# A change to a kernel

A Trainium2 kernel in raw Bass. Each change is traced through the code before it is run; then its result is given, and at the end why.

## The inputs

From the reference program:

~~~python
kernel_name = 'mk_sandwich_d1_jaxref_r4_fd27de'
_drawn_inputs = setup_inputs
def setup_inputs(seed: int=0):
    np.random.seed(seed)
    _w = jnp.asarray
    def _L0_attn_setup():
        import jax, jax.numpy as jnp
        import numpy as np
        key = jax.random.key(seed)
        k1, k2, k3 = jax.random.split(key, 3)
        B, L, D = (8, 1024, 256)
        s = 1.0 / np.sqrt(D)
        return {'x': jax.random.normal(k1, (B, L, D), dtype=jnp.float32), 'Wg': jax.random.normal(k2, (D, D), dtype=jnp.float32) * s, 'bg': jnp.zeros((D,), dtype=jnp.float32), 'Wo': jax.random.normal(k3, (D, D), dtype=jnp.float32) * s, 'bo': jnp.zeros((D,), dtype=jnp.float32)}
    _L0_attn_in = _L0_attn_setup()
    def _L0_ffn_setup():
        import jax, jax.numpy as jnp
        import numpy as np
        E = 8
        C = 320
        D = 256
        H = 1024
        B, S = (4, 512)
        key = jax.random.key(seed)
        ks = jax.random.split(key, 12)
        sc = 0.02
        return {'input': jax.random.normal(ks[0], (B, S, D), jnp.float32), 'router_w': jax.random.normal(ks[1], (D, E), jnp.float32) * sc, 'router_b': jnp.zeros((E,), jnp.float32), 'w1': jax.random.normal(ks[2], (E, D, H), jnp.float32) * sc, 'b1': jnp.zeros((E, H), jnp.float32), 'w2': jax.random.normal(ks[3], (E, H, D), jnp.float32) * sc, 'b2': jnp.zeros((E, D), jnp.float32), 'ow1': jax.random.normal(ks[4], (D, H), jnp.float32) * sc, 'ob1': jnp.zeros((H,), jnp.float32), 'ow2': jax.random.normal(ks[5], (H, D), jnp.float32) * sc, 'ob2': jnp.zeros((D,), jnp.float32)}
    _L0_ffn_in = _L0_ffn_setup()
    _d = {'L0_attn_x': _L0_attn_in['x'], 'L0_attn_Wg': _L0_attn_in['Wg'], 'L0_attn_bg': _L0_attn_in['bg'], 'L0_attn_Wo': _L0_attn_in['Wo'], 'L0_attn_bo': _L0_attn_in['bo'], 'L0_ffn_router_w': _L0_ffn_in['router_w'], 'L0_ffn_router_b': _L0_ffn_in['router_b'], 'L0_ffn_w1': _L0_ffn_in['w1'], 'L0_ffn_b1': _L0_ffn_in['b1'], 'L0_ffn_w2': _L0_ffn_in['w2'], 'L0_ffn_b2': _L0_ffn_in['b2'], 'L0_ffn_ow1': _L0_ffn_in['ow1'], 'L0_ffn_ob1': _L0_ffn_in['ob1'], 'L0_ffn_ow2': _L0_ffn_in['ow2'], 'L0_ffn_ob2': _L0_ffn_in['ob2']}
    _x0 = _d['L0_attn_x']
    _d['L0_attn_x'] = jax.random.normal(jax.random.fold_in(jax.random.key(seed), 1), (16, 1024, 256), dtype=_x0.dtype)
    del _x0
    return _d
def setup_inputs(seed=0):
    import zlib
    import numpy as np
    out = dict(_drawn_inputs(seed))
    spreads = {'L0_attn_bg': (0.0, 0.1),
     'L0_attn_bo': (0.0, 0.1),
     'L0_ffn_router_b': (0.0, 0.1),
     'L0_ffn_b1': (0.0, 0.1),
     'L0_ffn_b2': (0.0, 0.1),
     'L0_ffn_ob1': (0.0, 0.1),
     'L0_ffn_ob2': (0.0, 0.1)}
    factors = {}
    for name, (base, spread) in spreads.items():
        noise = np.random.default_rng([zlib.crc32(name.encode()), seed]).standard_normal(out[name].shape)
        drawn = base * np.exp(spread * noise) if base else spread * noise
        out[name] = jnp.asarray(drawn.astype(out[name].dtype))
    for name, factor in factors.items():
        out[name] = (out[name] * factor).astype(out[name].dtype)
    return out
~~~

## The kernel

This version passes the check below. Parts that the changes do not touch are left out, as marked.

~~~python
from contextlib import ExitStack
import concourse.bass as bass
from concourse import mybir
ALU = mybir.AluOpType
ACT = mybir.ActivationFunctionType
F32 = mybir.dt.float32
F32R = mybir.dt.float32r
BF16 = mybir.dt.bfloat16
I32 = mybir.dt.int32
AX_X = mybir.AxisListType.X
P = 128
D = 256
DC = D // P
H = 1024
HC = H // P
E = 8
C = 320
TG = 4
GT = TG * P
ROW = D + 3
PITCH = 260
# ... lines 22 to 27 stand in the diff
def grp(i, u, k):
    return i + (u + k) // 2, (u + k) % 2
def cnt(g, n, k):
    return g[0] * (2 * n) + (g[1] * n + k)
def landed(g, n=1):
# ... lines 33 to 38 stand in the diff
    B, L, _ = x.shape
    N = B * L
    NG = N // GT
    assert L == 2 * GT and Wg.shape == (D, D) and w1.shape == (E, D, H)
    out_rows = out.rearrange("b l d -> (b l) d")
    with ExitStack() as ctx:
        def sb(name, shape, dt=F32):
            return ctx.enter_context(nc.sbuf_tensor(name, shape, dt))
        def sem(name):
            return ctx.enter_context(nc.semaphore(name))
        def sems(name):
            return [sem(f"{name}{v}") for v in range(2)]
        xbuf = nc.dram_tensor("xbuf", [E * C, ROW], F32).ap()
        st = [sb(f"st{k}", [P, TG, 6]) for k in range(4)]
        stage = sb("stage", [P, 2, 2048])
        WgT = [sb(f"WgT_{p}", [P, DC, D], F32R) for p in ("hi", "lo")]
        WoT = [sb(f"WoT_{p}", [P, DC, D], F32R) for p in ("hi", "lo")]
        W1 = [[sb(f"W1_{p}{v}", [P, DC, H], F32R) for p in ("hi", "lo")] for v in range(2)]
        W2 = [[sb(f"W2_{p}{v}", [P, HC, D], F32R) for p in ("hi", "lo")] for v in range(2)]
        bias_rows = sb("bias_rows", [P, P])
        biasT = sb("biasT", [P, P])
        bo_b = sb("bo_b", [P, D])
        ob2_b = sb("ob2_b", [P, D])
        b2_b = sb("b2_b", [P, E, D])
# ... lines 63 to 67 left out
        xin = [sb(f"xin{v}", [P, TG, D]) for v in range(2)]
        xe = [xin[v][:].rearrange("p t d -> p (t d)")[:, 0:ET * PITCH].rearrange("p (t d) -> p t d", d=PITCH)
              for v in range(2)]
        tok = sb("tok", [P, TG, D])
# ... lines 72 to 77 left out
        hst_lo = sb("hst_lo", [P, DC, GT], F32R)
        att = sb("att", [P, TG, D])
        tok2 = sb("tok2", [P, TG, D])
        xfT_hi = sb("xfT_hi", [P, DC, GT], F32R)
        xfT_lo = sb("xfT_lo", [P, DC, GT], F32R)
        hid = [sb(f"hid{v}", [P, GT]) for v in range(2)]
        hid_hi = [sb(f"hid_hi{r}", [P, GT], F32R) for r in range(4)]
        hid_lo = [sb(f"hid_lo{r}", [P, GT], F32R) for r in range(4)]
        late = [W1[0][p][:].rearrange("p c h -> p (c h)") for p in range(2)]
        def hid_of(j, p, tail=False):
# ... lines 88 to 94 stand in the diff
            return buf[:].rearrange("p t d -> p (t d)").rearrange("p (c n) -> p c n", c=DC)
        W_raw = [outt[n][:, DC:2 * DC, :] for n in range(2)]
        xn_raw = [by_feature(ysb), by_feature(tok2)]
        xf_raw = by_feature(ysb)
        x1 = [sb(f"x1_{v}", [P, TG, PITCH]) for v in range(2)]
        rw = sb("rw", [P, DC, 2 * E], F32R)
        rw_raw = sb("rw_raw", [P, DC, 2 * E])
        neg_bg = sb("neg_bg", [P, DC])
        rb_b = sb("rb_b", [P, E])
        first = sb("first", [P, E])
# ... lines 105 to 112 left out
        rstd = {k: sb(f"rstd{k}", [P, TG]) for k in (0, 1, 3)}
        nmr = {k: sb(f"nmr{k}", [P, TG]) for k in (0, 1, 3)}
# ... lines 115 to 126 left out
        psT = ctx.enter_context(nc.psum_tensor("psT", [P, DC, GT], F32))
# ... lines 128 to 130 left out
        psA_t = psA[:].rearrange("p a (t d) -> p (a t) d", d=D)
        psY_t = psY[:].rearrange("p a (t d) -> p (a t) d", d=D)
        last_sum = (psY_t[:, 0, :], psA_t[:, 0, :], psY_t[:, 2, :])
        logitsT = psT[0:2 * E, 0, :]
        logits = psT[:, 1, 0:P].rearrange("p (t e) -> p t e", t=TG)
        ranks = psA[:, 1, 0:TG * E].rearrange("p (t e) -> p t e", t=TG)
        s_x_in = sems("s_x_in")
# ... lines 138 to 155 left out
        s_rw_hi = sem("s_rw_hi")
        s_rw_lo = sem("s_rw_lo")
        s_ow_hi = sem("s_ow_hi")
        s_ow_lo = sem("s_ow_lo")
        s_biasT = sem("s_biasT")
        s_st = [sem(f"s_st{k}") for k in range(4)]
        s_ag = [sem(f"s_ag{k}") for k in range(4)]
        s_ve = [sem(f"s_ve{k}") for k in range(4)]
        s_rs = [sem(f"s_rs{k}") for k in range(4)]
        s_nm = [sem(f"s_nm{k}") for k in range(4)]
# ... lines 166 to 171 stand in the diff
        s_keep = sem("s_keep")
        s_ngx = sem("s_ngx")
        s_scan = sem("s_scan")
        s_h_hi = sem("s_h_hi")
        s_h_lo = sem("s_h_lo")
        s_wo = sem("s_wo")
        s_att = sem("s_att")
        s_u = sem("s_u")
        s_x1 = sem("s_x1")
        s_tok2 = sem("s_tok2")
# ... lines 182 to 194 left out
        s_scat = sems("s_scat")
# ... lines 196 to 203 left out
        s_st_out = sems("s_st_out")
        s_we = [sems(f"s_we{m}_") for m in (1, 2)]
        s_we_hi = sem("s_we_hi")
        s_we_lo = sem("s_we_lo")
        s_xe = sems("s_xe")
        s_oidx = sem("s_oidx")
        s_pre = sem("s_pre")
        s_fin = sems("s_fin")
# ... lines 212 to 215 left out
        def stage_w1():
            return stage[:, 0, :].rearrange("p (c h) -> p c h", c=DC)
        def stage_w2():
            return stage[:, 1, :].rearrange("p (c d) -> p c d", c=HC)
        @block.sync
        def _(sp):
            def load(g):
                i, v = g
                sp.dma_start(xin[v][:], x[i, v * GT:(v + 1) * GT, :].rearrange("(t p) d -> p t d", p=P))\
                    .then_inc(s_x_in[v], 16)
# ... lines 226 to 237 left out
            for dst, src in ((bo_b[:], bo), (ob2_b[:], ob2), (rb_b[:], router_b)):
                sp.dma_start(dst, src.partition_broadcast(P)).then_inc(s_w["bcast"], 16)
# ... lines 240 to 247 left out
            def load_w1(e):
                i, v = e
                sp.dma_start(stage_w1(), w1[i * 2 + v].rearrange("(c p) h -> p c h", p=P)).then_inc(s_we[0][v], 16)
            def load_w2(e):
                i, v = e
                sp.dma_start(stage_w2(), w2[i * 2 + v].rearrange("(c p) d -> p c d", p=P)).then_inc(s_we[1][v], 16)
            def store(g):
                i, v = g
                t0 = sure(g)
                sp.wait_ge(s_out, cnt(g, 1, 1))
# ... lines 258 to 295 stand in the diff
                rows = xbuf.rearrange("(e c) w -> e c w", c=C)[ei]
                full = (C // P) * P
                sp.dma_start(xe[v][:, 0:C // P, 0:ROW], rows[0:full].rearrange("(t p) c -> p t c", p=P))\
                    .then_inc(s_xe[v], 16)
                sp.dma_start(xe[v][0:C - full, C // P, 0:ROW], rows[full:C]).then_inc(s_xe[v], 16)
            sp.wait_ge(s_we_hi, 4)
            sp.wait_ge(s_we_lo, 4)
            load_w1((0, 1))
            for v in range(2):
                sp.wait_ge(s_scat[v], landed((NG // 2 - 1, 0), TG))
# ... lines 306 to 309 left out
            load_w2((0, 1))
            def estep(i, u):
# ... lines 312 to 316 left out
                load_w1(far)
# ... lines 318 to 321 left out
                load_w2(far)
            for u in range(2):
                estep(0, u)
            with sp.Fori(1, E // 2 - 1) as i:
# ... lines 326 to 328 left out
        def _(pool):
# ... lines 330 to 339 left out
            pool.memset(zrow[:, D:D + 1], NOWHERE)
            pool.iota(first[:], pattern=[[-1, E]], base=E, channel_multiplier=0, allow_small_or_imprecise_dtypes=True)
            pool.iota(row0[:], pattern=[[C, E]], base=-1, channel_multiplier=0, allow_small_or_imprecise_dtypes=True)
            pool.iota(id_int[:], pattern=[[GT, 2], [P, TG]], base=0, channel_multiplier=1).then_inc(s_const, 1)
            pool.wait_ge(s_const, 1)
            for v in range(2):
                pool.tensor_copy(x1[v][:, :, D:D + 1], id_int[:, v, :].unsqueeze(2)).then_inc(s_id, 1)
            def deviation(k, g, n, extra=0, t0=0):
                pool.wait_ge(s_ve[k], cnt(g, 1, 1) + extra)
                pool.tensor_tensor(rstd[k][:, t0:n], veps[k][:, t0:n], mhalf[:, t0:n], ALU.pow).then_inc(s_rs[k], 1)
                pool.wait_ge(s_rs[k], cnt(g, 1, 1) + extra)
                pool.tensor_tensor(nmr[k][:, t0:n], nmean[k][:, t0:n], rstd[k][:, t0:n], ALU.mult).then_inc(s_nm[k], 1)
            def norm0(g):
# ... lines 353 to 362 stand in the diff
                i, v = g
                pool.wait_ge(s_nm[2], cnt(g, 1, 1))
                pool.wait_ge(s_idx, cnt(g, 1, 1))
                pool.sem_inc(s_held, 1)
                for t in tiles:
                    pool.indirect_dma_start(out=xbuf, out_offset=bass.IndirectOffsetOnAxis(idx[v][:, t:t + 1], 0),
                                            in_=x1[v][:, t, 0:ROW], in_offset=None, bounds_check=E * C - 1,
                                            oob_is_err=False).then_inc(s_scat[v], 16)
            def renumber(g):
                i, v = g
                if live(grp(i, v, -2), NG):
                    pool.wait_ge(s_scat[v], landed(grp(i, v, -2), TG))
                    pool.sem_inc(s_held, 1)
                    pool.tensor_scalar(x1[v][:, :, D:D + 1], x1[v][:, :, D:D + 1], float(2 * GT), None, ALU.add)\
                        .then_inc(s_id, 1)
            def deviation2(g):
                i, v = g
                pool.wait_ge(s_ve[2], cnt(g, 1, 1))
                pool.tensor_tensor(x1[v][:, :, D + 1:D + 2], veps[2][:].unsqueeze(2), mhalf[:].unsqueeze(2), ALU.pow)\
                    .then_inc(s_rs[2], 1)
                pool.wait_ge(s_rs[2], cnt(g, 1, 1))
                pool.tensor_tensor(x1[v][:, :, D + 2:D + 3], nmean[2][:].unsqueeze(2), x1[v][:, :, D + 1:D + 2], ALU.mult)\
                    .then_inc(s_nm[2], 1)
            def norm2(g):
# ... lines 387 to 392 left out
                pool.sem_inc(s_held, 1)
                for t in range(TG):
                    last = pool.tensor_scalar(tok2[:, t, :], x1[v][:, t, 0:D], x1[v][:, t, D + 1:D + 2],
                                              x1[v][:, t, D + 2:D + 3], ALU.mult, ALU.add)
                last.then_inc(s_tok2, 1)
            def state_lo(g):
                i, v = g
                pool.wait_ge(s_wo, cnt(g, 2, 0))
                for c in range(DC):
                    pool.wait_ge(s_h_hi, cnt(g, 2, c + 1))
                    pool.tensor_tensor(hst_lo[:, c, :], hst[v][:, c, :], hst_hi[:, c, :].bitcast(F32), ALU.subtract)\
# ... lines 404 to 415 stand in the diff
                    dispatch(now, range(TG))
                if live(far, NG):
                    state_lo(far)
            def overflow_lo(m, q, beside, n):
                W = (W1, W2)[m]
                for half in range(2):
                    cols = slice(q * 1024 + half * 512, q * 1024 + (half + 1) * 512)
                    hi = W[1][0][:].rearrange("p a b -> p (a b)")[:, cols]
                    dst = W[1][1][:].rearrange("p a b -> p (a b)")[:, cols]
                    pool.wait_ge(s_ow_hi, 2 * m + q + 1)
                    pool.wait_ge(beside, n)
                    pool.tensor_tensor(dst, stage[:, m, cols], hi.bitcast(F32), ALU.subtract).then_inc(s_ow_lo, 1)
            def first_step(now, nxt, far):
                overflow_lo(1, 0, s_att, cnt(nxt, 2, 1))
                deviation(1, nxt, TG)
                norm0(far)
# ... lines 432 to 435 left out
            def second_step(prev, now, nxt, far):
                norm0(far)
                deviation(3, prev, TG, t0=sure(prev))
                deviation(1, nxt, TG)
                renumber(nxt)
                norm2(nxt)
                dispatch(now, range(TG))
                state_lo(far)
            deviation(0, (0, 0), TG)
            deviation(0, (0, 1), TG)
            overflow_lo(0, 0, s_scan, 2)
            deviation(1, (0, 0), TG)
            overflow_lo(0, 1, s_x1, 1)
            deviation2((0, 0))
# ... lines 450 to 460 stand in the diff
                    pool.wait_ge(s_out, cnt(grp(i, v, -2), 1, 1) + NG)
                    pool.wait_ge(s_oidx, cnt(grp(i, v, -2), 1, 1))
                else:
                    pool.wait_ge(s_scat[v], landed((NG // 2 - 1, v), TG))
                    pool.wait_ge(s_out, cnt((NG // 2 - 1, v), 1, 1))
                pool.wait_ge(s_tok2, cnt(e, 1, 1) + NG)
                pool.sem_inc(s_held, 1)
                pool.tensor_copy(x1[v][:, 0:ET, 0:D + 1], xe[v][:, 0:ET, 0:D + 1]).then_inc(s_pre, 1)
            def rows_of(e):
                i, v = e
                pool.wait_ge(s_pre, cnt(e, 1, 1))
                if live(grp(i, v, -2), E):
                    pool.wait_ge(s_fin[v], landed(grp(i, v, -2), ET))
                pool.sem_inc(s_held, 1)
                pool.tensor_copy(oidx[v][:].unsqueeze(2), x1[v][:, 0:ET, D:D + 1]).then_inc(s_oidx, 1)
# ... lines 476 to 480 left out
            def store_rows(e):
# ... lines 482 to 484 left out
                pool.sem_inc(s_held, 1)
                for t in range(ET):
                    store_tile(v, t)
            def last_deviation(t):
                e, c = (E // 2 - 1, 1), slice(t, t + 1)
                pool.wait_ge(s_ve[3], cnt(e, 1, 1) + NG + t)
                pool.tensor_tensor(rstd[3][:, c], veps[3][:, c], mhalf[:, c], ALU.pow).then_inc(s_rs[3], 1)
            def last_store(t):
                pool.wait_ge(s_oidx, cnt((E // 2 - 1, 1), 1, 1))
                pool.wait_ge(s_tail_out, t + 1)
                pool.sem_inc(s_held, 1)
# ... lines 496 to 510 left out
            for v in range(2):
                pool.wait_ge(s_st_out[v], landed((NG // 2 - 1, 0)))
            estep(0, 1)
            with pool.Fori(1, E // 2 - 1) as i:
# ... lines 515 to 525 left out
            for v in range(2):
                pool.wait_ge(s_fin[v], landed((E // 2 - 1, 0), ET))
        @block.scalar
        def _(act):
            act.wait_ge(s_warm, 1)
            act.activation(warm[:], warm[:], ACT.Sigmoid)
            act.sem_inc(s_xn_hi, 2 * DC)
            act.sem_inc(s_h_hi, 2 * DC)
            act.sem_inc(s_xf_hi, DC)
            act.sem_inc(s_hid_hi, HC)
# ... lines 536 to 548 left out
            def norm1(g):
                act.wait_ge(s_nm[1], cnt(g, 1, 1))
                act.wait_ge(s_att, cnt(g, 2, 2))
                for t in range(TG):
                    last = act.activation(att[:, t, :], att[:, t, :], ACT.Identity, bias=nmr[1][:, t:t + 1],
                                          scale=rstd[1][:, t:t + 1])
                last.then_inc(s_u, 1)
            def norm3(g, n, base=0, t0=0):
                act.wait_ge(s_nm[3], cnt(g, 1, 1) + base)
                act.wait_ge(s_y, cnt(g, 2, 2) + 2 * base)
                for t in range(t0, n):
                    last = act.activation(ysb[:, t, :], ysb[:, t, :], ACT.Identity, bias=nmr[3][:, t:t + 1],
                                          scale=rstd[3][:, t:t + 1])
                last.then_inc(s_z, 1)
            def xn_hi(g):
                act.wait_ge(s_gate, cnt(g, 2, 0))
                for c in range(DC):
                    act.wait_ge(s_T0, cnt(g, 2, c + 1))
                    act.activation(xnT_hi[:, c, :], psT[:, c, :], ACT.Copy).then_inc(s_xn_hi, 1)
# ... lines 568 to 579 left out
            def xf_hi(g, n, base=0, turned=psT):
# ... lines 581 to 593 left out
            def weights_hi(e, j):
                i, v = e
                m, q = j // 4, j % 4
                if q == 0:
                    act.wait_ge(s_we[m][v], landed(e))
                dst = (W1, W2)[m][v][0][:].rearrange("p a b -> p (a b)")
                act.activation(dst[:, q * 512:(q + 1) * 512], stage[:, m, q * 512:(q + 1) * 512], ACT.Copy)\
                    .then_inc(s_we_hi, 1)
            def step(i, u):
                now, nxt, far = grp(i, u, 0), grp(i, u, 1), grp(i, u, 2)
                run, up, ahead = live(now, NG), live(nxt, NG), live(far, NG)
                def hidden(js):
                    if run:
                        for j in js:
                            relu(now, j, GT, biasT[:, OB1 + j:OB1 + j + 1], at=sure(now) * P)
                if not up:
                    logits_out(now)
                hidden(range(0, 1))
                if up and run:
                    logits_out(now)
                hidden(range(1, 2))
                norm3(grp(i, u, -1), TG, t0=sure(grp(i, u, -1)))
                hidden(range(2, 4))
                if ahead:
                    xn_hi(far)
                if up:
                    norm1(nxt)
                hidden(range(4, 5))
                if not ahead:
                    for j in range(4 * u, 4 * u + 4):
                        weights_hi((0, 0), j)
                hidden(range(5, 6))
                if ahead:
                    sigmoid(far)
                hidden(range(6, 8))
                if up:
                    xf_hi(nxt, GT)
                if ahead:
                    state_hi(far)
# ... lines 633 to 669 left out
            def overflow_hi(m, q):
                dst = (W1, W2)[m][1][0][:].rearrange("p a b -> p (a b)")
                act.wait_ge(s_w[("ow1", "ow2")[m]], 16)
                act.activation(dst[:, q * 1024:(q + 1) * 1024], stage[:, m, q * 1024:(q + 1) * 1024], ACT.Copy)\
                    .then_inc(s_ow_hi, 1)
            def xn_copy(g, cs):
                for c in cs:
                    act.wait_ge(s_T0, cnt(g, 2, c + 1))
                    act.activation(xn_raw[g[1]][:, c, :], psT[:, c, :], ACT.Copy).then_inc(s_xn_raw, 1)
# ... lines 679 to 682 left out
            def first_norm0(g):
                act.wait_ge(s_nm[0], cnt(g, 1, 1))
                act.wait_ge(s_T0, cnt(g, 2, 0))
                for t in range(TG):
                    last = act.activation(tok[:, t, :], xin[g[1]][:, t, :], ACT.Identity, bias=nmr[0][:, t:t + 1],
                                          scale=rstd[0][:, t:t + 1])
                last.then_inc(s_tok, 1)
# ... lines 690 to 709 left out
            with act.Fori(1, NG // 2 - 1) as i:
                for u in range(2):
                    step(i, u)
            for u in range(2):
                step(NG // 2 - 1, u)
# ... lines 715 to 736 left out
            with act.Fori(1, E // 2 - 1) as i:
# ... lines 738 to 742 left out
        def _(dve):
# ... lines 744 to 748 left out
            dve.sem_inc(s_xn_lo, 2 * DC)
            dve.sem_inc(s_xf_lo, DC)
            dve.sem_inc(s_hid_lo, HC)
            def read_rows(k, src, n, t0=0):
                for t in range(t0, n):
                    last = dve.bn_stats(st[k][:, t, :], src(t))
                last.then_inc(s_st[k], 1)
            def moments(k, g, n, base=0, t0=0):
                dve.wait_ge(s_st[k], cnt(g, 1, 1) + base)
                dve.sem_inc(s_held_v, 1)
                for t in range(t0, n):
                    last = dve.bn_aggr(mv[k][:, t, :], st[k][:, t, :])
                last.then_inc(s_ag[k], 1)
                dve.wait_ge(s_nm[k], cnt(g, 1, 0) + base)
                dve.wait_ge(s_ag[k], cnt(g, 1, 1) + base)
                dve.tensor_scalar(veps[k][:, t0:n].unsqueeze(2), mv[k][:, t0:n, 1:2], EPS, None, ALU.add)
                dve.tensor_scalar(nmean[k][:, t0:n].unsqueeze(2), mv[k][:, t0:n, 0:1], -1.0, None, ALU.mult)\
                    .then_inc(s_ve[k], 1)
            def stats(k, src, g, n, base=0):
                read_rows(k, src, n)
# ... lines 769 to 776 stand in the diff
            def xn_lo(g):
                dve.wait_ge(s_gate, cnt(g, 2, 0))
                for c in range(DC):
                    dve.wait_ge(s_xn_hi, cnt(g, 2, c + 1))
                    dve.tensor_tensor(xnT_lo[:, c, :], psT[:, c, :], xnT_hi[:, c, :].bitcast(F32), ALU.subtract)\
# ... lines 782 to 790 stand in the diff
                    dve.wait_ge(s_h_lo, cnt(grp(i, v, -2), 2, 2))
                for c in cs:
                    gated(g, c)
                    scanned(g, c)
            def gated(g, c):
                dve.wait_ge(s_keep, cnt(g, 2, c + 1))
                dve.scalar_tensor_tensor(out=ngx[:, c, :], in0=keep[:, c, :], scalar=-1.0, in1=psT[:, c, :],
                                         op0=ALU.add, op1=ALU.mult).then_inc(s_ngx, 1)
            def scanned(g, c):
                i, v = g
# ... lines 801 to 806 left out
            def attended(g):
                for a in range(2):
                    dve.wait_ge(s_wo, cnt(g, 2, a + 1))
                    dve.tensor_tensor(att[:, 2 * a:2 * a + 2, :], psA_t[:, 2 * a:2 * a + 2, :],
                                      bo_b[:].unsqueeze(1).to_broadcast([P, 2, D]), ALU.add).then_inc(s_att, 1)
            def stats1(g):
                dve.wait_ge(s_att, cnt(g, 2, 2))
                stats(1, lambda t: att[:, t, :], g, TG)
            def residual1(g):
                i, v = g
# ... lines 817 to 822 stand in the diff
                i, v = g
                dve.wait_ge(s_z, cnt(g, 1, 1))
                if live(grp(i, v, -2), NG):
                    dve.wait_ge(s_st_out[v], landed(grp(i, v, -2)))
                t0 = sure(g)
                dve.tensor_tensor(outt[v][:, t0:TG, :], ysb[:, t0:TG, :], x1[v][:, t0:TG, 0:D], ALU.add)\
                    .then_inc(s_out, 1)
            def read_rows2a(g):
                dve.wait_ge(s_x1, cnt(g, 1, 1))
                read_rows(2, lambda t: x1[g[1]][:, t, 0:D], TG)
            def stats2(g):
                read_rows2a(g)
                moments(2, g, TG)
            def xf_lo(g, n, base=0, turned=psT):
# ... lines 837 to 864 left out
            def place(g):
# ... lines 866 to 880 left out
                if live(grp(i, v, -2), NG):
                    dve.wait_ge(s_scat[v], landed(grp(i, v, -2), TG))
# ... lines 883 to 887 left out
            def result(g, bias, n, base=0, t0=0):
# ... lines 889 to 891 left out
                if t0:
                    dve.tensor_tensor(ysb[:, t0:n, :], psY_t[:, t0:n, :], bias.to_broadcast([P, n - t0, D]), ALU.add)\
                        .then_inc(s_y, 2)
                    return
                for a in range(2):
                    k = min(n - 2 * a, 2)
                    dve.tensor_tensor(ysb[:, 2 * a:2 * a + k, :], psY_t[:, 2 * a:2 * a + k, :],
                                      bias.to_broadcast([P, k, D]), ALU.add).then_inc(s_y, 1)
            def read_rows3(g, n, base=0, t0=0):
                dve.wait_ge(s_y, cnt(g, 2, 2) + 2 * base)
                read_rows(3, lambda t: ysb[:, t, :], n, t0)
            def stats3(g, n, base=0, t0=0):
                read_rows3(g, n, base, t0)
                moments(3, g, n, base, t0)
            def weights_lo(e, j):
# ... lines 907 to 909 left out
                dst = (W1, W2)[m][v][1][:].rearrange("p a b -> p (a b)")[:, q * 512:(q + 1) * 512]
                dve.wait_ge(s_we_hi, cnt(e, 8, j + 1))
                dve.tensor_tensor(dst, stage[:, m, q * 512:(q + 1) * 512], hi.bitcast(F32), ALU.subtract)\
                    .then_inc(s_we_lo, 1)
            def norm2(g, src, n, base=0):
                i, v = g
                if base:
                    dve.wait_ge(s_xe[v], landed(g, 2))
# ... lines 918 to 920 left out
                for t in range(n):
                    last = dve.tensor_scalar(tok2[:, t, :], src[v][:, t, 0:D], src[v][:, t, D + 1:D + 2],
                                             src[v][:, t, D + 2:D + 3], ALU.mult, ALU.add)
                last.then_inc(s_tok2, 1)
            def residual3(e):
# ... lines 926 to 928 left out
                if live(grp(i, v, -2), E):
                    dve.wait_ge(s_fin[v], landed(grp(i, v, -2), ET))
                dve.sem_inc(s_held_v, 1)
                dve.tensor_tensor(outt[v][:, 0:ET, :], ysb[:, 0:ET, :], x1[v][:, 0:ET, 0:D], ALU.add)\
# ... lines 933 to 943 left out
            def last_out(e, t):
# ... lines 945 to 947 left out
                dve.scalar_tensor_tensor(out=outt[v][:, t, :], in0=ysb[:, t, :], scalar=rstd[3][:, t:t + 1],
                                         in1=x1[v][:, t, 0:D], op0=ALU.mult, op1=ALU.add).then_inc(s_tail_out, 1)
            def last_rows(e):
# ... lines 951 to 956 left out
                dve.wait_ge(s_fin[v], landed(grp(i, v, -2), ET))
# ... lines 958 to 961 left out
            def rows3(e, n):
                dve.wait_ge(s_nm[3], cnt(e, 1, 1) + NG)
                for t in range(n):
                    last = dve.tensor_scalar(ysb[:, t, :], ysb[:, t, :], rstd[3][:, t:t + 1], nmr[3][:, t:t + 1],
                                             ALU.mult, ALU.add)
                last.then_inc(s_z, 1)
            def step(i, u):
                now, nxt, far = grp(i, u, 0), grp(i, u, 1), grp(i, u, 2)
                run, up, ahead = live(now, NG), live(nxt, NG), live(far, NG)
                def low(*js):
# ... lines 972 to 977 stand in the diff
                    place(now)
                    low(1)
                else:
                    low(0, 1)
                if run and up:
                    choose(now)
# ... lines 984 to 994 stand in the diff
                if ahead:
                    xn_lo(far)
                if up:
                    residual1(nxt)
                    stats2(nxt)
                low(4, 5)
                if ahead:
                    recurrence(far)
                else:
                    if up:
                        norm2(nxt, x1, TG)
                    for j in range(4 * u, 4 * u + 4):
                        weights_lo((0, 0), j)
# ... lines 1008 to 1021 stand in the diff
                    result(now, ob2_b[:].unsqueeze(1), TG, t0=sure(now))
                if run and up:
                    stats3(now, TG, t0=sure(now))
            def first_step(now, nxt, far, next_x):
                dve.wait_ge(s_rw_hi, 1)
                dve.tensor_tensor(rw[:, :, E:2 * E], rw_raw[:, :, 0:E], rw[:, :, 0:E].bitcast(F32), ALU.subtract)\
                    .then_inc(s_rw_lo, 1)
                turned_lo(0, WgT)
                turned_lo(1, WoT)
                attended(nxt)
                dve.sem_inc(s_h_lo, DC)
                stats1(nxt)
                stats0(far)
# ... lines 1035 to 1040 left out
                stats0(next_x)
# ... lines 1042 to 1047 left out
            def second_step(prev, now, nxt, far, next_x):
# ... lines 1049 to 1067 left out
                read_rows0(next_x)
                low(7)
                xf_lo(nxt, GT)
                moments(0, next_x, TG)
# ... lines 1072 to 1077 left out
            def first_rows(k, dst, src, n=1):
                dve.wait_ge(s_nm[k], n)
                for t in range(TG):
                    last = dve.tensor_scalar(dst[:, t, :], src[:, t, 0:D], rstd[k][:, t:t + 1], nmr[k][:, t:t + 1],
                                             ALU.mult, ALU.add)
                return last
            stats0((0, 0))
            first_rows(0, tok, xin[0]).then_inc(s_tok, 1)
            dve.wait_ge(s_biasT, 1)
            dve.tensor_scalar(neg_bg[:], biasT[:, BG:BG + DC], -1.0, None, ALU.mult).then_inc(s_biasT, 1)
            dve.wait_ge(s_T0, DC)
            dve.tensor_copy(xn_raw[0][:, 1, :], psT[:, 1, :]).then_inc(s_xn_raw_v, 1)
            stats0((0, 1))
            recurrence((0, 0))
            dve.wait_ge(s_w["bcast"], 48)
            attended((0, 0))
            dve.sem_inc(s_h_lo, DC)
            stats1((0, 0))
            gated((0, 1), 0)
            first_rows(1, att, att).then_inc(s_u, 1)
            residual1((0, 0))
            stats2((0, 0))
            gated((0, 1), 1)
            scanned((0, 1), 0)
            norm2((0, 0), x1, TG)
            scanned((0, 1), 1)
# ... lines 1104 to 1110 stand in the diff
                step(*grp(NG // 2 - 2, u, 0))
            last_group = (NG // 2 - 1, 1)
            def estep(i, u):
                prev, now, nxt = grp(i, u, -1), grp(i, u, 0), grp(i, u, 1)
                for j in range(HC):
                    lo(now, j, C, EL1, tail=not live(nxt, E))
                    if j == 0:
                        if live(prev, E):
                            read_rows3(prev, ET, NG)
                        else:
                            read_rows3(last_group, TG)
                    if j == 1:
                        if live(prev, E):
                            moments(3, prev, ET, NG)
                        else:
                            moments(3, last_group, TG)
# ... lines 1127 to 1144 left out
            with dve.Fori(1, E // 2 - 1) as i:
# ... lines 1146 to 1151 left out
        def _(pe):
# ... lines 1153 to 1166 left out
            def split_product(dst, w, ws, r, rs, k, last_k):
                w_hi, w_lo = w[0][ws], w[1][ws]
                r_hi, r_lo = r[0][rs], r[1][rs]
                pe.matmul(dst, w_hi, r_hi, start=(k == 0), stop=False)
                pe.matmul(dst, w_hi, r_lo, start=False, stop=False)
                return pe.matmul(dst, w_lo, r_hi, start=False, stop=(k == last_k))
            ALL = slice(None)
            def transposes0(g):
                pe.wait_ge(s_tok, cnt(g, 1, 1))
                prev = grp(g[0], g[1], -2)
                if live(prev, NG):
                    pe.wait_ge(s_oh, cnt(prev, 1, 1))
                for c in range(DC):
                    for t in range(TG):
                        last = pe.transpose(psT[:, c, t * P:(t + 1) * P], tok[:, t, c * P:(c + 1) * P], ident[:])
                    last.then_inc(s_T0, 1)
# ... lines 1183 to 1206 left out
            def transposes1(g, n, base=0):
                pe.wait_ge(s_tok2, cnt(g, 1, 1) + base)
                if base == 0:
# ... lines 1210 to 1212 left out
                    elif live(g, NG):
# ... lines 1214 to 1218 left out
                for c in range(DC):
                    for t in range(n):
                        last = pe.transpose(psT[:, c, t * P:(t + 1) * P], tok2[:, t, c * P:(c + 1) * P], ident[:])
# ... lines 1222 to 1234 left out
            def logits_by_token(g):
                pe.wait_ge(s_lgT_sb, cnt(g, 1, 1))
                pe.sem_inc(s_held_pe, 1)
                pe.transpose(psT[:, 1, 0:P], lgT[:], ident[:]).then_inc(s_lg, 1)
# ... lines 1239 to 1254 left out
            def layer2(g, j, n, w, base=0, t0=0, tail=False):
                pe.wait_ge(s_hid_lo, cnt(g, HC, j + 1) + base)
                for t in range(t0, n):
                    tile = (ALL, slice(t * P, (t + 1) * P))
                    hi, lo_ = hid_of(j, 0, tail)[tile], hid_of(j, 1, tail)[tile]
                    dst = last_sum[t] if tail else psY_t[:, t, :]
                    pe.matmul(dst, hi, w[0][:, j, :], start=(j == 0 and (tail or t % 2 == 0)), stop=False,
                              skip_group_check=True)
                    pe.matmul(dst, hi, w[1][:, j, :], start=False, stop=False, skip_group_check=True)
                    last = pe.matmul(dst, lo_, w[0][:, j, :], start=False, stop=(j == HC - 1), skip_group_check=True)
# ... lines 1265 to 1267 left out
            def step(i, u):
                now, nxt, far = grp(i, u, 0), grp(i, u, 1), grp(i, u, 2)
                run, up, ahead = live(now, NG), live(nxt, NG), live(far, NG)
                if run:
                    pe.wait_ge(s_xf_hi, cnt(now, 2, 2))
                    pe.wait_ge(s_xf_lo, cnt(now, 2, 2))
                if run and not up:
                    route(now)
                    layer1(now, 0, GT, W1[1])
                    logits_by_token(now)
                    layer1(now, 1, GT, W1[1])
                elif run:
                    layer1(now, 0, GT, W1[1])
                    route(now)
                    layer1(now, 1, GT, W1[1])
                if up:
                    project(nxt, range(0, 2))
                    logits_by_token(now)
                    project(nxt, range(2, TG))
                for j in range(2, HC):
                    if run:
# ... lines 1289 to 1294 stand in the diff
                        layer2(now, j - 2, TG, W2[1])
                    if j == 5 and ahead:
                        gate(far)
                if up:
                    transposes1(nxt, TG)
                elif run:
                    transposes1((0, 0), ET, NG)
                if run:
                    layer2(now, HC - 2, TG, W2[1])
                    layer2(now, HC - 1, TG, W2[1])
            def gate_whole(g):
                if g[1]:
                    pe.wait_ge(s_att, cnt(g, 2, 0))
                for m in range(DC):
                    for k in range(DC):
                        if g[1]:
                            pe.wait_ge(s_xn_raw, 2 + k)
                        elif k:
# ... lines 1313 to 1402 left out
            keep_clock(3)
            project_whole(A, 0)
            project_whole(A, 1)
            pe.wait_ge(s_ngx, cnt(A, 2, 2))
            transposes0(B)
            keep_clock(2)
            gate_whole(B)
            keep_clock(4)
            keep_clock(24)
            project_whole(B, 0)
# ... lines 1413 to 1419 stand in the diff
                step(NG // 2 - 1, u)
            def estep(i, u):
                now, nxt = grp(i, u, 0), grp(i, u, 1)
                pe.wait_ge(s_we_lo, cnt(now, 8, 4))
                pe.wait_ge(s_xf_hi, cnt(now, 2, 2) + 2 * NG)
                pe.wait_ge(s_xf_lo, cnt(now, 2, 2) + 2 * NG)
                if not live(nxt, E):
                    for j in range(HC):
                        layer1(now, j, C, W1[u], EL1)
                        if j == 3:
# ... lines 1430 to 1453 left out
            with pe.Fori(1, E // 2 - 1) as i:
# ... lines 1455 to 1474 left out
~~~

## The check

Each version is built for the chip and then run in the instruction-level simulator with its race detector on. The run must end, and the outputs must be finite and agree with the reference within bounds. A version can fail by a data race, a semaphore race, a deadlock, NaN or inf, wrong values, a read of memory that it has not written, or a refusal by the build. The simulator fills memory that was never written with NaN and refuses most reads of bytes that still belong to an earlier tile.

## Change 1, to the kernel above

~~~diff
--- before.py
+++ after.py
@@ -22,6 +22,7 @@
 ET = -(-C // P)
 QUAD = P // TG
 SQ = 32
+PIPED = 6
 EPS = 1e-5
 NOWHERE = 1.0e6
 TIE = 2.0 ** -25
@@ -33,6 +34,8 @@
     return g[0] * (16 * n) + 16 * n
 def live(g, n):
     return not isinstance(g[0], int) or 0 <= 2 * g[0] + g[1] < n
+def piped(g):
+    return not isinstance(g[0], int) or 2 * g[0] + g[1] >= PIPED
 def sure(g):
     return C // P if isinstance(g[0], int) and 2 * g[0] + g[1] == 0 else 0
 def sandwich_kernel(nc, x, Wg, bg, Wo, bo, router_w, router_b, w1, b1, w2, b2, ow1, ob1, ow2, ob2, out):
@@ -88,7 +91,10 @@
             if tail and j >= 4:
                 return late[p][:, (j - 4) * GT:(j - 3) * GT]
             return (hid_hi, hid_lo)[p][j % 4]
-        tok_blocks = late[1][:, 0:TG * D].bitcast(F32).rearrange("p (t d) -> p t d", d=D)
+        tok_blocks = [stage[:, 1, v * TG * D:(v + 1) * TG * D].rearrange("p (t d) -> p t d", d=D) for v in range(2)]
+        x_ahead = stage[:, 0, 0:TG * D].rearrange("p (t d) -> p t d", d=D)
+        def xin_of(g):
+            return x_ahead if piped(g) else xin[g[1]]
         ysb = sb("ysb", [P, TG, D])
         outt = [sb(f"outt{v}", [P, TG, D]) for v in range(2)]
         def by_feature(buf):
@@ -166,6 +172,7 @@
         s_tok = sem("s_tok")
         s_T0 = sem("s_T0")
         s_blocks = sems("s_blocks")
+        s_x_ahead = sems("s_x_ahead")
         s_xn_hi = sem("s_xn_hi")
         s_xn_lo = sem("s_xn_lo")
         s_gate = sem("s_gate")
@@ -258,38 +265,52 @@
                 sp.dma_start(out[i, v * GT + t0 * P:(v + 1) * GT, :].rearrange("(t p) d -> p t d", p=P),
                              outt[v][:, t0:TG, :])\
                     .then_inc(s_st_out[v], 16)
+            def load_ahead(g):
+                i, v = g
+                sp.wait_ge(s_tok, cnt(g, 1, 0))
+                sp.dma_start(x_ahead, x[i, v * GT:(v + 1) * GT, :].rearrange("(t p) d -> p t d", p=P))\
+                    .then_inc(s_x_ahead[v], 16)
             def exchange_blocks(g):
                 i, v = g
                 src = tok[:].rearrange("p t d -> p (t d)").rearrange("p (n c) -> p n c", c=P)
-                dst = tok_blocks.rearrange("p t d -> p (t d)").rearrange("p (n c) -> p n c", c=P)
+                dst = tok_blocks[v].rearrange("p t d -> p (t d)").rearrange("p (n c) -> p n c", c=P)
                 sp.wait_ge(s_tok, cnt(g, 1, 1))
+                sp.wait_ge(s_T0, cnt(grp(i, v, -1), 2, 0))
                 for a in range(P // SQ):
                     for b in range(P // SQ):
                         sp.dma_start(dst[a * SQ:(a + 1) * SQ, :, b * SQ:(b + 1) * SQ],
                                      src[b * SQ:(b + 1) * SQ, :, a * SQ:(a + 1) * SQ]).then_inc(s_blocks[v], 16)
-            def step(i, u, later=True):
-                prev, nxt, turn, far = grp(i, u, -1), grp(i, u, 1), grp(i, u, 2), grp(i, u, 3)
-                if later and live(turn, NG):
-                    exchange_blocks(turn)
+            def step(i, u):
+                prev, nxt, far, beyond = grp(i, u, -1), grp(i, u, 1), grp(i, u, 3), grp(i, u, 4)
+                if piped(beyond) and live(beyond, NG):
+                    load_ahead(beyond)
                 if live(prev, NG):
                     store(prev)
                 if live(far, NG):
                     sp.wait_ge(s_x1, cnt(nxt, 1, 1))
                     load(far)
+                    if piped(far):
+                        exchange_blocks(far)
             sp.wait_ge(s_x1, 1)
             load((1, 0))
-            step(0, 0, later=False)
+            step(0, 0)
             sp.wait_ge(s_ow_hi, 4)
             sp.wait_ge(s_ow_lo, 8)
             sp.wait_ge(s_l2, HC)
-            load_w1((0, 0))
-            load_w2((0, 0))
-            step(0, 1, later=False)
-            with sp.Fori(1, NG // 2 - 2) as i:
+            step(0, 1)
+            for u in range(2):
+                step(1, u)
+            with sp.Fori(2, NG // 2 - 2) as i:
                 for u in range(2):
                     step(i, u)
-            for u in range(4):
-                step(*grp(NG // 2 - 2, u, 0))
+            step(NG // 2 - 2, 0)
+            sp.wait_ge(s_tok, NG)
+            load_w1((0, 0))
+            step(NG // 2 - 2, 1)
+            sp.wait_ge(s_T0, 2 * NG)
+            load_w2((0, 0))
+            for u in range(2):
+                step(NG // 2 - 1, u)
             def load_rows(e):
                 i, v = e
                 ei = i * 2 + v
@@ -353,10 +374,14 @@
                 i, v = g
                 deviation(0, g, TG)
                 pool.wait_ge(s_nm[0], cnt(g, 1, 1))
-                pool.wait_ge(s_T0, cnt(g, 2, 0))
+                before = grp(i, v, -1)
+                if piped(before):
+                    pool.wait_ge(s_blocks[before[1]], landed((before[0] - PIPED // 2, before[1]), (P // SQ) ** 2))
+                else:
+                    pool.wait_ge(s_T0, cnt(g, 2, 0))
                 pool.sem_inc(s_held, 1)
                 for t in range(TG):
-                    last = pool.tensor_scalar(tok[:, t, :], xin[v][:, t, :], rstd[0][:, t:t + 1], nmr[0][:, t:t + 1],
+                    last = pool.tensor_scalar(tok[:, t, :], xin_of(g)[:, t, :], rstd[0][:, t:t + 1], nmr[0][:, t:t + 1],
                                               ALU.mult, ALU.add)
                 last.then_inc(s_tok, 1)
             def dispatch(g, tiles):
@@ -404,12 +429,17 @@
                         .then_inc(s_h_lo, 1)
             def step(i, u):
                 prev, now, nxt, far = grp(i, u, -1), grp(i, u, 0), grp(i, u, 1), grp(i, u, 2)
-                if live(far, NG):
-                    norm0(far)
+                beyond = grp(i, u, 3)
                 if live(prev, NG):
                     deviation(3, prev, TG, t0=sure(prev))
+                if not piped(far):
+                    norm0(far)
+                elif live(beyond, NG):
+                    norm0(beyond)
                 if live(nxt, NG):
                     deviation(1, nxt, TG)
+                    if piped(beyond) and not piped(far):
+                        norm0(beyond)
                     renumber(nxt)
                     norm2(nxt)
                 if live(now, NG):
@@ -450,11 +480,13 @@
             pool.wait_ge(s_xbuf0, 16)
             first_step((0, 0), (0, 1), (1, 0))
             second_step((0, 0), (0, 1), (1, 0), (1, 1))
-            with pool.Fori(1, NG // 2 - 1) as i:
+            for u in range(2):
+                step(1, u)
+            with pool.Fori(2, NG // 2 - 2) as i:
                 for u in range(2):
                     step(i, u)
-            for u in range(2):
-                step(NG // 2 - 1, u)
+            for u in range(4):
+                step(*grp(NG // 2 - 2, u, 0))
             def keep_rows(e):
                 i, v = e
                 if live(grp(i, v, -2), E):
@@ -769,8 +801,11 @@
                 moments(k, g, n, base)
             def read_rows0(g):
                 i, v = g
-                dve.wait_ge(s_x_in[v], landed(g))
-                read_rows(0, lambda t: xin[v][:, t, :], TG)
+                if piped(g):
+                    dve.wait_ge(s_x_ahead[v], landed((i - PIPED // 2, v)))
+                else:
+                    dve.wait_ge(s_x_in[v], landed(g))
+                read_rows(0, lambda t: xin_of(g)[:, t, :], TG)
             def stats0(g):
                 read_rows0(g)
                 moments(0, g, TG)
@@ -782,9 +817,9 @@
                         .then_inc(s_xn_lo, 1)
             def turn_blocks(g):
                 i, v = g
-                dve.wait_ge(s_blocks[v], landed((i - 2, v), (P // SQ) ** 2))
+                dve.wait_ge(s_blocks[v], landed((i - PIPED // 2, v), (P // SQ) ** 2))
                 for c in range(DC):
-                    dve.transpose(psT[:, c, :], tok_blocks[:, :, c * P:(c + 1) * P]).then_inc(s_T0, 1)
+                    dve.transpose(psT[:, c, :], tok_blocks[v][:, :, c * P:(c + 1) * P]).then_inc(s_T0, 1)
             def recurrence(g, cs=range(DC)):
                 i, v = g
                 if live(grp(i, v, -2), NG):
@@ -817,6 +852,8 @@
                 if live(grp(i, v, -2), NG):
                     dve.wait_ge(s_scat[v], landed(grp(i, v, -2), TG))
                     dve.wait_ge(s_out, cnt(grp(i, v, -2), 1, 1))
+                if piped(g):
+                    dve.wait_ge(s_x_in[v], landed(g))
                 dve.wait_ge(s_u, cnt(g, 1, 1))
                 dve.tensor_tensor(x1[v][:, :, 0:D], att[:], xin[v][:], ALU.add).then_inc(s_x1, 1)
             def residual2(g):
@@ -972,6 +1009,8 @@
                     if run:
                         for j in js:
                             lo(now, j, GT, at=sure(now) * P)
+                if piped(grp(i, u, 3)) and not piped(far):
+                    stats0(grp(i, u, 3))
                 if not up:
                     choose(now)
                     low(0)
@@ -984,11 +1023,11 @@
                 if up:
                     attended(nxt)
                     stats1(nxt)
+                if ahead and piped(far):
+                    turn_blocks(far)
                 if live(grp(i, u, -1), NG):
                     residual2(grp(i, u, -1))
                 low(2)
-                if ahead:
-                    turn_blocks(far)
                 if run and up:
                     place(now)
                 low(3)
@@ -1008,14 +1047,12 @@
                 low(6)
                 if run and not up:
                     norm2((0, 0), xe, ET, NG)
-                next_x = grp(i, u, 3)
+                next_x = grp(i, u, 4 if piped(grp(i, u, 3)) else 3)
                 if live(next_x, NG):
-                    read_rows0(next_x)
+                    stats0(next_x)
                 low(7)
                 if up:
                     xf_lo(nxt, GT)
-                if live(next_x, NG):
-                    moments(0, next_x, TG)
                 if run and not up:
                     xf_lo((0, 0), C, NG)
                 if run:
@@ -1104,7 +1141,9 @@
             dve.wait_ge(s_w["b2"], 16)
             first_step(*(grp(0, 0, k) for k in range(4)))
             second_step(*(grp(0, 0, k) for k in range(5)))
-            with dve.Fori(1, NG // 2 - 2) as i:
+            for u in range(2):
+                step(1, u)
+            with dve.Fori(2, NG // 2 - 2) as i:
                 for u in range(2):
                     step(i, u)
             for u in range(4):
@@ -1289,6 +1328,8 @@
                         layer1(now, j, GT, W1[1])
                         if j == 2:
                             pe.wait_ge(s_y, cnt(now, 2, 0))
+                    if j == 3 and ahead and not piped(far):
+                        transposes0(far)
                     if run:
                         if j == (3 if up else 2):
                             rank(now)
@@ -1413,7 +1454,9 @@
             first_transposes1(A, psY)
             first_step(A, B, (1, 0))
             second_step(A, B, (1, 0), (1, 1))
-            with pe.Fori(1, NG // 2 - 1) as i:
+            for u in range(2):
+                step(1, u)
+            with pe.Fori(2, NG // 2 - 1) as i:
                 for u in range(2):
                     step(i, u)
             for u in range(2):
~~~

### Trace

1. The hunks, in order.
 - `PIPED = 6` and `piped(g)`: true for a symbolic index or for group number 2i+v >= 6.
 - `tok_blocks` moves from `late[1]` (W1) to two halves of `stage[:, 1]`. `x_ahead` is `stage[:, 0, 0:1024]`. `xin_of` selects between `x_ahead` and `xin`.
 - New semaphores `s_x_ahead[0..1]`.
 - SP: `load_ahead` is new, `exchange_blocks` gains a `s_T0` wait, `step` is reordered, steps 2 and 3 are peeled, and `load_w1`/`load_w2` move to the end.
 - Pool: `norm0` changes its free-wait on `tok` and its source; `step` moves `norm0` one group ahead; loop 2..13.
 - DVE: `read_rows0`, `turn_blocks` and `residual1` change waits; `step` changes the order of `stats0` and `turn_blocks`; loop 2..13.
 - PE: `transposes0(far)` at j == 3 for far groups that are not piped; loop 2..14.

2. Numbers. x is (16, 1024, 256), so N = 16384, GT = 512 and NG = 32. Write n = 2i+u for a step or group. `cnt(g, 1, k)` = n+k, `cnt(g, 2, k)` = 2n+k, and `landed(g)` = 16i+16.

3. Space and operands. `stage` is [P, 2, 2048] F32. Two halves of 1024 fill `stage[:, 1]`, and `x_ahead` takes half of `stage[:, 0]`. No new allocation is made. The DVE transpose reads F32 from SBUF and writes F32 to PSUM as before, so each written element is 4 bytes wide, as the Trainium skill's PSUM page requires of VectorE.

4. Does the early use of `stage` overwrite ow1/ow2 before they are split? SP passes `sp.wait_ge(s_ow_hi, 4)` and `sp.wait_ge(s_ow_lo, 8)` before `step(0, 1)`. `overflow_lo` adds two per call, and four (m, q) calls make 8. The first `load_ahead` comes later, in step 2. Closed.

5. SP steps by hand. `load(far)` is for group n+3 and `load_ahead(beyond)` for group n+4.
 - Before the steps: `load((1, 0))`, group 2.
 - n=0: beyond 4, not piped; `load` of 3.
 - n=1: beyond 5, not piped; `load` of 4.
 - n=2, `step(1, 0)`: beyond = grp(1,0,4) = (3,0), group 6, piped and live. The first action is `load_ahead((3, 0))`, with `sp.wait_ge(s_tok, cnt(g, 1, 0))` = 3*2+0 = 6. Only after that come `store` of group 1 and `load` of far = (2,1), group 5.

6. Question: what brings `s_tok` to 6? `transposes0(g)` waits `cnt(g, 1, 1)`, so group g raises it to g+1. Groups 0 and 1 come from `first_rows(0, tok, xin[0])` and `first_norm0`, and each later group from `norm0`, one increment each. The new `sp.wait_ge(s_tok, NG)` agrees with one per group. So 6 means that `norm0` of groups 0..5 has run.

7. What does `norm0` of group 5 need? On Pool it runs in step 3 (far = 5, not piped). It starts with `deviation(0, g, TG)`, which waits `s_ve[0]` >= 6, given by DVE `moments(0, (2,1))`. DVE reaches group 5 in step 2: `next_x = grp(i, u, 4 if piped(grp(i, u, 3)) else 3)`, where grp(1,0,3) = (2,1) is group 5 and not piped, so `stats0((2,1))`. Its `read_rows0` takes the `else` branch, because 5 < 6: `dve.wait_ge(s_x_in[v], landed(g))`, that is `s_x_in[1]` >= 48.

8. Who supplies 48 on `s_x_in[1]`? Each `load` adds 16, and groups 1, 3 and 5 use v=1. Groups 1 and 3 give 32. The remaining 16 is `load` of group 5, which step 5 placed behind the wait for `s_tok` >= 6 on the same SP queue. The SP sequencer executes its wait before it can issue the DMA that follows; the Trainium skill's page on DMA says that a semaphore wait happens on the issuing sequencer before dispatch.

9. Could group 5 arrive by another path? Initial loads in SP's left-out lines run before `load((1, 0))`, when `xin[1]` still has to serve groups 1 and 3. The formula `landed((2,1))` counts exactly three loads on that semaphore, and the printed calls load group 5 only in `step(1, 0)`. `load_ahead` raises `s_x_ahead`, which `read_rows0` of group 5 does not consult. Nothing closes the suspicion. The cycle is SP wait `s_tok` 6 -> Pool `norm0` of 5 -> DVE `stats0` of 5 -> SP `load` of 5, behind the first wait.

10. Is the same cycle present in a middle trip? At n=10, `load_ahead` of 14 waits `s_tok` >= 14, so tok of group 13. That is normalised from `x_ahead`, filled by `load_ahead` of 13 at n=9. It does not need `load` of 13 at n=10. The steady loop is sound on this point; only the first piped group, whose predecessor still reads `xin`, closes the ring.

11. Other places. `exchange_blocks(g)` waits `s_T0` >= 2(g-1), so group g-2, the former user of that half, has been turned. `norm0` of 7 waits `s_blocks[0]` >= landed((0,0), 16) = 256, the 16 DMAs of group 6. `residual1` waits `s_x_in` for piped groups, whose `xin` DVE no longer waits for in `read_rows0`. These close.

12. Tail. Pool's last `norm0` is of group 31 at n=28; DVE's `stats0` of 31 is at n=27. `load_w1` waits `s_tok` 32 and `load_w2` waits `s_T0` 64, so stage's last readers are covered. `turn_blocks` now precedes `place(now)`; parts of `place` are left out, so its use of `psT` is not judged.

13. Weighing. The ring of steps 5 to 9 is independent of timing: SP stops in `step(1, 0)`, DVE at the end of its step 2, and Pool in its step 3. No later access is reached, so no ordering fault there can come first. The forecast is a deadlock.

Verdict before the run: it deadlocks (chance of passing: 4 in 100).

### Result

The version deadlocked.

~~~text
DeadlockException: Deadlock detected!
simulate(): machine quiescent with 37 timeline(s) still parked — deadlock:
  core 0 I-1482: parked on SemWait { wait: SyncWait { sync_type: semaphore, id: 186, ant_name: Some("s_l1"), wait_mode: sem_ge_reg, wait_value: None, wait_reg: Some("Activation_tmp_1479") }, receive_overhead_ns: 4 }
  core 0 I-2804: parked on SemWait { wait: SyncWait { sync_type: semaphore, id: 101, ant_name: Some("s_x_in1"), wait_mode: sem_ge_imm, wait_value: Some(48), wait_reg: None }, receive_overhead_ns: 7 }
  core 0 I-5136: parked on SemWait { wait: SyncWait { sync_type: semaphore, id: 189, ant_name: Some("s_hid_lo"), wait_mode: sem_ge_imm, wait_value: Some(24), wait_reg: None }, receive_overhead_ns: 29 }
[cut]
~~~

## Trying a fix

Steps 5 to 9 found this ring. The DVE is parked on `s_x_in1` at 48, the third load of `xin[1]`, group 5. SP holds that load behind `load_ahead((3, 0))`, whose `s_tok` 6 needs group 5. The `s_l1` and `s_hid_lo` lines likely follow; the list is cut. `load(far)` must come first.

~~~diff
--- before.py
+++ after.py
@@ -283,6 +283,4 @@
             def step(i, u):
                 prev, nxt, far, beyond = grp(i, u, -1), grp(i, u, 1), grp(i, u, 3), grp(i, u, 4)
-                if piped(beyond) and live(beyond, NG):
-                    load_ahead(beyond)
                 if live(prev, NG):
                     store(prev)
@@ -290,4 +288,6 @@
                     sp.wait_ge(s_x1, cnt(nxt, 1, 1))
                     load(far)
+                    if piped(beyond) and live(beyond, NG):
+                        load_ahead(beyond)
                     if piped(far):
                         exchange_blocks(far)
~~~

In step n, `store(prev)` and `load(far)` wait only for `s_out` of n-1 and `s_x1` of n+1, both given on the DVE before `stats0(next_x)` needs `x_ahead`. At n=2 group 5 now loads before the wait for `s_tok` 6, and `norm0` of 5 needs nothing later from SP. The loads keep their number and buffers. The remaining risk is a fault in the switch to blocks or in `psT` that the early stop hid. Chance of passing: 77 in 100.

The patched version passed the check.

The run confirms that the order inside SP's `step` was the fault; it was not run on a chip. The patch cures it: group 5 is loaded before the wait that needs it. It also holds `load_ahead` in every later trip behind `store(prev)`, the wait for `s_x1` and `load(far)`. By step 10 the steady trips did not need that order, so the patch orders more than the fault required. Nothing else of the change is taken back, and the printed code shows no second place to mend.

## Why change 1 failed

The rule is that a queue must not wait for a count that depends, directly or through other engines, on an instruction that stands later in that same queue; here it is a DMA. It comes from the code together with the Trainium skill's DMA page, by which the issuing sequencer waits before dispatch. A chip would hang too (not run).

Before the change, SP's first wait in a trip was in `exchange_blocks(turn)`, for `s_tok` of group n+2. That group's `x` had been loaded in an earlier step, so the wait never needed the `load(far)` behind it.

The trace in hindsight. The forecast before the first run was right, and steps 5 to 9 decided it. One placement is loose. Step 13 says "DVE at the end of its step 2", but `stats0(next_x)` precedes `low(7)`, `xf_lo`, `result` and `stats3`. Pool, by the code, would then stop in step 3 already at `deviation(3, prev, ...)`, before `norm0` of group 5. Step 6 says that a count of 6 means `norm0` of groups 0 to 5, but groups 0 and 1 are raised by `first_rows` and `first_norm0`, as the same step says earlier; the count stands. Step 9 rests partly on left-out initial loads, step 4 partly on an unprinted fourth `overflow_lo` call; the parked wait for 48 settles the former. The order that step 12 gives, `turn_blocks` before `place(now)`, holds, but its "now" wrongly makes it new: by the diff it was so before, and `turn_blocks` moved only ahead of `residual2` and `low(2)`. The first run did not reach the `place` question of step 12; the patched version's pass leaves no simulator objection there.

To carry over. When a wait is put ahead of other work in an in-order queue, check whether the awaited count depends on anything that stands later in that same queue. Check the first trips apart from the steady ones, above all where the preceding group still uses the old buffer.
